# A change to a kernel

A Trainium2 kernel in raw Bass. Each change is traced through the code before it is run; then its result is given, and at the end why.

## The inputs

From the reference program:

~~~python
kernel_name = 'mk_decoder_preln_d2_seqx_r8_0bf1c4'
~~~

The reference program's inputs, by name, type and shape:

~~~text
x: float32 [2, 512, 128]
ctx_1024: float32 [2, 77, 128]
L0_attn_Wq: float32 [128, 128]
L0_attn_Wk: float32 [128, 128]
L0_attn_Wv: float32 [128, 256]
L0_attn_Wg: float32 [128, 256]
L0_attn_gk_w1: float32 [128, 16]
L0_attn_gk_w2: float32 [16, 128]
L0_attn_gk_b: float32 [128]
L0_attn_Wo: float32 [256, 128]
L0_attn_rms_w: float32 [64]
L0_xattn_in_proj_weight: float32 [384, 128]
L0_xattn_in_proj_bias: float32 [384]
L0_xattn_out_w: float32 [128, 128]
L0_xattn_out_b: float32 [128]
L0_ffn_ln1_weight: float32 [128]
L0_ffn_ln1_bias: float32 [128]
L0_ffn_ln2_weight: float32 [128]
L0_ffn_ln2_bias: float32 [128]
L0_ffn_qkv_weight: float32 [192, 128]
L0_ffn_proj_weight: float32 [128, 128]
L0_ffn_router_weight: float32 [8, 128]
L0_ffn_moe_w1: float32 [8, 128, 256]
L0_ffn_moe_w2: float32 [8, 256, 128]
L1_attn_wq: float32 [128, 1024]
L1_attn_wk: float32 [128, 1024]
L1_attn_wv: float32 [128, 1024]
L1_attn_wo: float32 [1024, 128]
L1_attn_rel_bias: float32 [32, 16]
L1_xattn_w_sim: float32 [384]
L1_xattn_b_sim: float32 [1]
L1_xattn_W_qv: float32 [512, 128]
L1_xattn_b_qv: float32 [128]
L1_ffn_W_in: float32 [128, 512]
L1_ffn_b_in: float32 [512]
L1_ffn_W_out: float32 [512, 128]
L1_ffn_b_out: float32 [128]
~~~

## The kernel

This version passes the check below. Parts that the changes do not touch are left out, as marked.

~~~python
from contextlib import ExitStack
import numpy as np
import concourse.bass as bass
from concourse import mybir
F32 = mybir.dt.float32
F16 = mybir.dt.float16
ALU = mybir.AluOpType
ACT = mybir.ActivationFunctionType
AX = mybir.AxisListType
P = 128
NT = 8
NG = 2
TG = 4
TOK = NT * P
S = TG * P
EPS = 1e-5
GH, GK, GV = 4, 32, 64
DV = GH * GV
# ... lines 19 to 22 left out
XH, XD, XS = 16, 8, 77
# ... lines 24 to 27 left out
GN = HG * XS
PIECE = -(-GN // 3)
PIECES = [(a, min(PIECE, GN - a)) for a in range(0, GN, PIECE)]
# ... lines 31 to 64 left out
def build(nc, x, cols, rows, wa, gk2, wb, wc, ctx_rows, cst, spread, of_head, onehot, rel_bias, w1, w2, twqkv, two, out):
    bias_dram = nc.dram_tensor("bias_rows", [TH, P, NREL], F32, kind="Internal").ap()
    stack = ExitStack()
    with stack:
# ... lines 69 to 72 left out
        banks = stack.enter_context(nc.psum_tensor("bank", [P, 8, 512], F32))
        bank = [banks[:, i, :] for i in range(8)]
# ... lines 75 to 83 left out
        spr = sb("spr", [XS, GN])
# ... lines 85 to 90 left out
        def col(name):
            return colp[:, COL[name]:COL[name] + 1]
        def row(name, n=P, parts=P):
            return rowp[0:parts, ROW[name]:ROW[name] + n]
        X = sb("X", [P, NT, P])
        XB = sb("XB", [P, NT, P])
        Y = sb("Y", [P, NT, P])
        Z = sb("Z", [P, NT, P])
        YT = sb("YT", [P, TOK])
# ... lines 100 to 108 left out
        VX = sb("VX", [XS, NG, P])
# ... lines 110 to 122 left out
        with ExitStack() as held:
# ... lines 124 to 142 left out
            V = gla("V", [P, NT, DV])
            SG = gla("SG", [P, NT, DV])
# ... lines 145 to 147 left out
            OB = gla("OB", [P, NT, DV])
# ... lines 149 to 152 left out
            OT = V[:, :, :].rearrange("p t d -> p (t d)").rearrange("p (n c) -> p n c", n=2)
        band = sb("band", [P, TH, BAND])
        with ExitStack() as held:
            def moe(name, shape, dtype=F32):
                return held.enter_context(nc.sbuf_tensor(name, shape, dtype))
            QT = moe("QT", [P, 2, TOK], F16)
# ... lines 159 to 237 left out
        sm = {n: sem(n) for n in names}
        block = stack.enter_context(nc.Block())
        @block.sync
        def _(sp):
# ... lines 242 to 254 left out
            sp.dma_start(spr[:, :], spread[:, 0:GN]).then_inc(sm["ld_d"], 16)
            for c, at, chunk, first, n in head_of_pair():
                sp.dma_start(inhead[at:at + n, c, :], of_head[first:first + n, chunk * XH:chunk * XH + HG]).then_inc(sm["ld_d"], 16)
            sp.dma_start(ctxr[:, :, :], ctx_rows.rearrange("b s d -> s b d")).then_inc(sm["ld_d"], 16)
# ... lines 259 to 262 left out
            sp.wait_ge(sm["x_done"], 2)
# ... lines 264 to 280 left out
            def pair_out(pair, u):
                src = two[bass.ds(pair * P, P), :].rearrange("(h p) c -> p h c", p=TD)
                for half in (slice(0, TD), slice(TD, P)):
                    sp.dma_start(wos[u][half, :, :], src).then_inc(sm[f"ts{u}"], 16)
            def stack_pair(done, u):
# ... lines 286 to 290 left out
                for h in range(2):
                    for half in (slice(0, TD), slice(TD, P)):
                        sp.dma_start(TK[u][half, :, h, :], RAWK[TD * h:TD * h + TD, :, :]).then_inc(sm[f"stack{u}"], 16)
# ... lines 294 to 314 left out
            for g in range(NG):
                sp.wait_ge(sm["x_done"], 10 + g + 1)
                sp.dma_start(outr[:, TG * g:TG * g + TG, :], X[:, TG * g:TG * g + TG, :]).then_inc(sm["st_out"], 16)
            sp.wait_ge(sm["ld_b"], 64)
            sp.wait_ge(sm["ld_d"], LD_D)
# ... lines 320 to 323 left out
        def _(pool):
# ... lines 325 to 335 left out
            gp.tensor_tensor(o, o, rmsc[:, :].to_broadcast([P, 2 * P]), ALU.mult).then_inc(sm["go_weight"], 1)
# ... lines 337 to 349 left out
            gp.tensor_tensor(halves[:, :], head[:, 0:XH // 2], head[:, XH // 2:XH], ALU.add).then_inc(sm["kx_ready"], 1)
            pool.wait_ge(sm["kx_ready"], 1)
            gp.tensor_tensor(inside[:, :], halves[:, 0:HG], halves[:, HG:2 * HG], ALU.add).then_inc(sm["kx_ready"], 1)
# ... lines 353 to 357 left out
            gp.tensor_tensor(KB[:, :], KB[:, :], KH[:, :], ALU.subtract).then_inc(sm["kx_ready"], 1)
            pool.wait_ge(sm["kx_ready"], 5)
            expand_keys(1)
            pool.wait_ge(sm["ld_d"], LD_D)
            for c, (_, n) in enumerate(PIECES):
                m = inhead[0:n, c, :].rearrange("p (h o) -> p h o", o=1).to_broadcast([n, HG, XD])
                gp.tensor_copy(HB[0:n, c, :].rearrange("p (h d) -> p h d", d=XD), m).then_inc(sm["vb_ready"], 1)
            def quantise_weights():
# ... lines 366 to 370 left out
                gp.tensor_scalar(WQ[:, :], WQ[:, :], MAGIC, None, ALU.add).then_inc(sm["wq_ready"], 1)
                pool.wait_ge(sm["wq_ready"], 2)
                gp.tensor_scalar(WQ[:, :], WQ[:, :], MAGIC, 127.0, ALU.subtract, ALU.min).then_inc(sm["wq_ready"], 1)
# ... lines 374 to 376 left out
            for g in range(NG):
                t = slice(TG * g, TG * g + TG)
                pool.wait_ge(sm["x_done"], 2 + g - 1)
                b = row("out_b").rearrange("p (o d) -> p o d", o=1).to_broadcast([P, TG, P])
                gp.tensor_tensor(XB[:, t, :], X[:, t, :], b, ALU.add).then_inc(sm["xb_ready"], 1)
            def split_weights(name, e, u):
# ... lines 383 to 386 left out
                gp.tensor_tensor(dst[:, 1, :], w, dst[:, 0, :], ALU.subtract).then_inc(sm[f"{name}_split"], 1)
# ... lines 388 to 396 left out
            for g in range(NG):
                t = slice(TG * g, TG * g + TG)
                pool.wait_ge(sm["h2_ready"], g + 1)
                gp.tensor_tensor(X[:, t, :], X[:, t, :], H2[:, t, :], ALU.add).then_inc(sm["xh_ready"], 1)
# ... lines 401 to 424 left out
            def split_part(i, u, part):
# ... lines 426 to 429 left out
                else:
                    pool.wait_ge(sm["tw_split"], (i * 2 + u) * 2 + 1)
                    gp.tensor_tensor(WP[u][:, 1, :], w, WP[u][:, 0, :], ALU.subtract).then_inc(sm["tw_split"], 1)
# ... lines 433 to 436 left out
            def t5_step(i, n, s, last):
                if on(s, LAG, last):
# ... lines 439 to 443 left out
                    gp.tensor_tensor(x_tile, x_tile, OS[:, r % 2, :], ALU.add).then_inc(sm["to_ready"], 1)
# ... lines 445 to 457 left out
            for g in range(NG):
                t = slice(TG * g, TG * g + TG)
                pool.wait_ge(sm["x_done"], 8 + g - 1)
                b = row("b_qv").rearrange("p (o d) -> p o d", o=1).to_broadcast([P, TG, P])
                gp.tensor_tensor(XB[:, t, :], X[:, t, :], b, ALU.add).then_inc(sm["xb_ready"], 1)
            for g in range(NG):
                t = slice(TG * g, TG * g + TG)
                pool.wait_ge(sm["x_done"], 10 + g - 1)
                b = row("b_out").rearrange("p (o d) -> p o d", o=1).to_broadcast([P, TG, P])
                gp.tensor_tensor(XB[:, t, :], X[:, t, :], b, ALU.add).then_inc(sm["xb_ready"], 1)
        @block.scalar
        def _(act):
            sc = nc.scalar
            count = [0]
            def link(ins):
                count[0] += 1
                ins.then_inc(sm["act_c"], 1)
                act.wait_ge(sm["act_c"], count[0])
            eps, one = konst[:, 0:1], konst[:, 1:2]
            def rstd_of(n, g):
                t = slice(TG * g, TG * g + TG)
                act.wait_ge(sm["ln_var"], nth_norm(n, g))
                link(sc.activation(lnv[:, t], mv[:, t, 1], ACT.Ln, bias=eps))
                sc.activation(rstd[:, t], lnv[:, t], ACT.Exp, scale=-0.5).then_inc(sm["ln_rstd"], 1)
            def take_yt(m, g, scale=None, bias=None):
                act.wait_ge(sm["ln_tp"], 2 * m + g + 1)
                dst = YT[:, S * g:S * g + S]
                if scale is None:
                    ins = sc.copy(dst, bank[6 + g][:, :])
                else:
                    ins = sc.activation(dst, bank[6 + g][:, :], ACT.Identity, bias=bias, scale=scale)
                ins.then_inc(sm["ln_yt"], 1)
            act.preload_act_table_set("natural_log_exp_and_others")
            act.wait_ge(sm["konst_ready"], 2)
            for g in range(NG):
                rstd_of(0, g)
            for g in range(NG):
                take_yt(0, g)
            for g in range(NG):
                act.wait_ge(sm["h1_mm"], g + 1)
                sc.copy(H1[:, S * g:S * g + S], bank[4 + g][0:LR, :]).then_inc(sm["h1_ready"], 1)
            for g in range(NG):
                c = slice(S * g, S * g + S)
# ... lines 501 to 503 left out
                sc.activation(LA[:, c], LA[:, c], ACT.Ln, bias=one).then_inc(sm["l_ready"], 1)
            act.wait_ge(sm["ld_a"], 48)
            act.wait_ge(sm["vx_ready"], 1)
            sc.activation(KB[:, :], bank[7][:, 0:NG * XS], ACT.Identity, bias=col("bk")).then_inc(sm["kb_ready"], 1)
            act.wait_ge(sm["bias_mm"], 1)
            sc.copy(biasr[:, :], bank[6][0:TH, :]).then_inc(sm["bias_ready"], 1)
            act.wait_ge(sm["konst_ready"], KONST)
            for g in range(NG):
                c = slice(S * g, S * g + S)
# ... lines 513 to 516 left out
                sc.activation(E0[:, c], G[:, c], ACT.Exp, scale=1 / 16).then_inc(sm["e_ready"], 1)
            act.wait_ge(sm["qs_ready"], 1)
            for h in range(GH):
                r = slice(GK * h, GK * h + GK)
                sc.copy(QX[r, 0:TG, h, :], QS[r, 0:S].rearrange("p (t c) -> p t c", c=P)).then_inc(sm["qx_ready"], 1)
            for g in range(NG):
                act.wait_ge(sm["kp_tp"], g + 1)
                sc.copy(KPT[:, TG * g:TG * g + TG, :], bank[4 + g][:, :].rearrange("p (t c) -> p t c", c=P)).then_inc(sm["kpt_ready"], 1)
                if g == 0:
                    act.preload_act_table_set("silu_and_others")
# ... lines 527 to 533 stand in the diff
                act.wait_ge(sm["vg_mm"], t + 1)
                sc.copy(V[:, t, :], bank[6 + t % 2][:, 0:DV])
                sc.activation(SG[:, t, :], bank[6 + t % 2][:, DV:2 * DV], ACT.Silu).then_inc(sm["vg_ready"], 1)
            act.preload_act_table_set("natural_log_exp_and_others")
            def rms_of(g):
                c = slice(TG * GH * g, TG * GH * (g + 1))
                act.wait_ge(sm["ss_ready"], g + 1)
                link(sc.activation(SL[:, c], SS[:, c], ACT.Ln, bias=eps, scale=1 / GV))
                sc.activation(SR[:, c], SL[:, c], ACT.Exp, scale=-0.5).then_inc(sm["sr_ready"], 1)
# ... lines 543 to 575 stand in the diff
                a = P if i < TG else 0
                sc.copy(QKV[:, i, a:192], bank[i % 4][:, a:192]).then_inc(sm["qkv_ready"], 1)
            def take_att(g):
                act.wait_ge(sm["att_mm"], g + 1)
                sc.copy(ATT[:, S * g:S * g + S], bank[4 + g][:, :]).then_inc(sm["att_ready"], 1)
            rstd_of(2, 1)
            take_yt(2, 0, col("ln1w"), col("ln1b"))
            rstd_of(3, 1)
            for i in range(TG):
                take_qkv(i)
            take_yt(2, 1, col("ln1w"), col("ln1b"))
# ... lines 587 to 592 left out
            for g in range(NG):
                rstd_of(4, g)
            for g in range(NG):
                take_yt(3, g, col("ln2w"), col("ln2b"))
            for g in range(NG):
                c = slice(S * g, S * g + S)
                act.wait_ge(sm["ln_yt"], 6 + g + 1)
                sc.copy(YM[:, 0, c], YT[:, c]).then_inc(sm["ym_hi"], 1)
# ... lines 601 to 603 left out
            with act.Fori(0, NE // 2) as i:
                for u in range(2):
                    n = (i * 2 + u) * 4
                    act.wait_ge(sm["eo_mm"], (i * 2 + u) * 2 - 2 + 4)
                    def high(j):
                        act.wait_ge(sm["gel_ready"], n + j + 1 + 4)
                        fb, half = j // 2, j % 2
                        sc.copy(HID[u][:, 0, fb, S * half:S * half + S], HF[:, j, :]).then_inc(sm["hid_hi"], 1)
# ... lines 612 to 620 left out
            sc.copy(WIN[:, :], bank[2][:, :]).then_inc(sm["win_ready"], 1)
            for g in range(NG):
                rstd_of(5, g)
            for g in range(NG):
                act.wait_ge(sm["ln_tp"], 2 * 4 + g + 1)
                sc.copy(YP[:, 0, S * g:S * g + S], bank[6 + g][:, :]).then_inc(sm["ym_hi"], 1)
            def high_part(i, j, u, banks=2):
                kind, g = PROJECTIONS[j]
                act.wait_ge(sm["pj_mm"], i + j + 1)
                src, c = bank[JOB_BANKS[j % banks]][:, 0:2 * P], slice(2 * P * g, 2 * P * g + 2 * P)
                if kind == "v":
                    ins = sc.copy(TV[u][:, 2 * g:2 * g + 2, :, 0, :], src.rearrange("p (t h d) -> p t h d", h=2, d=TD))
                else:
                    ins = sc.copy((RAWQ if kind == "q" else RAWK)[:, 0, c], src)
# ... lines 635 to 637 left out
            def t5_step(i, n, s, last):
# ... lines 639 to 644 left out
                if on(s, 6, last):
# ... lines 646 to 649 left out
                    sc.copy(CTT[:, r % 2, :], bank[4][:, 0:P]).then_inc(sm["ctt_ready"], 1)
                if on(s, 2, last):
# ... lines 652 to 655 left out
                    sc.activation(PE_[:, r % 2, :], SN[:, r % 2, :], ACT.Exp, bias=nmx[:, r % 2:r % 2 + 1], scale=-1.0,
# ... lines 657 to 663 left out
                if on(s, 3, last):
                    r = s - 3
                    act.wait_ge(sm["tt_mm"], n - 2)
                    sc.copy(PT1[:, r % 4, :], bank[2 + r % 2][:, :]).then_inc(sm["pt1_ready"], 1)
                if last and s == NORM_STEP + 2:
                    rstd_of(6, 0)
            t5_steps(act, t5_step)
            act.wait_ge(sm["rj_mm"], 1)
            sc.activation(rowj[:, :], bank[0][0:1, 0:NG * XS], ACT.Identity, bias=row("b_sim", 1, 1)).then_inc(sm["rj_ready"], 1)
            rstd_of(6, 1)
            for g in range(NG):
                take_yt(5, g)
# ... lines 676 to 680 left out
            for g in range(NG):
                sc.activation(eb[:, TG * g:TG * g + TG], M[:, TG * g:TG * g + TG], ACT.Exp, bias=nmb[:, g:g + 1]).then_inc(sm["eb_ready"], 1)
            for g in range(NG):
                act.wait_ge(sm["ast_mm"], g + 1)
                sc.copy(AST[:, g, :], bank[(2, 6)[g]][0:XS, :]).then_inc(sm["ast_ready"], 1)
            for g in range(NG):
                act.wait_ge(sm["hq_mm"], g + 1)
                sc.copy(HQ[:, S * g:S * g + S], bank[g][:, :]).then_inc(sm["hq_copied"], 1)
            for g in range(NG):
                rstd_of(7, g)
            act.preload_act_table_set("gelu_and_others")
            act.wait_ge(sm["sc_x_ready"], 1)
            for g in range(NG):
                for j in range(FB):
                    n = 4 * g + j
                    act.wait_ge(sm["hm_mm"], n + 1)
                    sc.activation(HT[:, j, S * g:S * g + S], bank[n % 4][:, :], ACT.Gelu, bias=col(f"bin{j}"),
                                  scale=sgel[:, j:j + 1]).then_inc(sm["ht_ready"], 1)
        @block.tensor
        def _(pe):
            mm = nc.tensor.matmul
            def tr(out_, in_, n=P):
                return nc.tensor.transpose(out_, in_, ident[0:n, 0:n])
            def keep_busy(b, n):
                for _ in range(n):
                    mm(bank[b][:, 2 * P:3 * P], ones[:, :], ones[:, :], start=True, stop=True)
            def norm_half(n, src, g):
                pe.wait_ge(sm["ln_y"], nth_norm(n, g))
                for t in range(TG):
                    ins = tr(bank[6 + g][:, P * t:P * t + P], src[:, TG * g + t, :])
                ins.then_inc(sm["ln_tp"], 1)
            def norm_t(n, m, src, spare=None, between=0):
                for g in range(NG):
                    if g and spare is not None:
                        keep_busy(spare, between)
                    norm_half(n, src, g)
            def wA_(name, n):
                return wA[:, WA[name]:WA[name] + n]
            def wB_(name, n, off=0):
                return wB[:, WB[name] + off:WB[name] + off + n]
            pe.wait_ge(sm["ld_cs"], 16)
            norm_t(0, 0, Y)
            pe.wait_ge(sm["ld_a"], 48)
            for g in range(NG):
                pe.wait_ge(sm["ln_yt"], g + 1)
                mm(bank[4 + g][0:LR, :], wA_("gk1", LR), YT[:, S * g:S * g + S], start=True, stop=True).then_inc(sm["h1_mm"], 1)
# ... lines 727 to 730 left out
            mm(bank[7][:, 0:NG * XS], wB_("in", P, P), wB_("ctxT", NG * XS), start=True, stop=True).then_inc(sm["kv_x_mm"], 1)
            for b in range(NG):
                ins = mm(bank[7][0:XS, 2 * P + P * b:3 * P + P * b], wB_("ctxT", XS, XS * b), wB_("in", P, 2 * P), start=True, stop=True)
            ins.then_inc(sm["kv_x_mm"], 1)
            for g in range(NG):
                c = slice(S * g, S * g + S)
                mm(bank[g][:, :], wA_("q", P), YT[:, c], start=True, stop=True)
                mm(bank[2 + g][:, :], wA_("k", P), YT[:, c], start=True, stop=True).then_inc(sm["qk_mm"], 1)
# ... lines 739 to 744 left out
            for t in range(2):
                mm(bank[6 + t][:, :], YT[:, P * t:P * t + P], wA_("vg", 2 * DV), start=True, stop=True).then_inc(sm["vg_mm"], 1)
            for g in range(NG):
                pe.wait_ge(sm["kp_ready"], g + 1)
                for t in range(TG):
                    ins = tr(bank[4 + g][:, P * t:P * t + P], KP[:, S * g + P * t:S * g + P * t + P])
                ins.then_inc(sm["kp_tp"], 1)
            def gla_a(i):
                pe.wait_ge(sm["qx_ready"], GH * (i // TG + 1))
                pe.wait_ge(sm["kp_ready"], 2)
                if i >= 2:
                    pe.wait_ge(sm["am_ready"], i - 1)
                for r in range(2):
                    ins = mm(bank[i % 2][CH * r:CH * r + CH, 0:DV], KC[:, P * i + CH * r:P * i + CH * r + CH],
                             QX[:, i, :, CH * r:CH * r + CH], start=True, stop=True)
                ins.then_inc(sm["a_mm"], 1)
            def gla_kv(i):
                pe.wait_ge(sm["kpt_ready"], i // TG + 1)
                pe.wait_ge(sm["vg_ready"], i + 1)
                for r in range(2):
# ... lines 765 to 771 left out
                    mm(bank[2 + r][:, 0:DV], KPT[CH * r:CH * r + CH, i, :], V[CH * r:CH * r + CH, i, :],
                       start=True, stop=True).then_inc(sm["kv_mm"], 1)
            def gla_o(i):
                pe.wait_ge(sm["kpt_ready"], 2)
                pe.wait_ge(sm["am_ready"], i + 1)
                if i >= 2:
                    pe.wait_ge(sm["ob_ready"], i - 1)
# ... lines 779 to 782 left out
                             start=(h == 0), stop=False, skip_group_check=True)
                for r in range(2):
                    c = 2 * i + r
                    if c % CB == 0:
                        continue
                    pe.wait_ge(sm["st_ready"], c // CB * (CB - 1) + c % CB)
                    ins = mm(o[CH * r:CH * r + CH, 0:DV], QP[:, CH * c:CH * c + CH], ST[:, c % 4, :],
                             start=False, stop=True, skip_group_check=True)
                ins.then_inc(sm["o_mm"], 1)
# ... lines 792 to 797 stand in the diff
                gla_kv(i)
                if i + 3 < NT:
# ... lines 800 to 839 stand in the diff
                    for j in range(XH // HG):
                        r = slice(HR * j, HR * j + HR)
                        ins = mm(bank[j][:, 0:GN], QT[r, q_part, P * i:P * i + P], KX[r, k_part, i // TG, :, :].rearrange("p h s -> p (h s)"),
                                 start=(k == 0), stop=(k == 2))
                ins.then_inc(sm["s_mm"], 1)
            def ctx_o(i):
                pe.wait_ge(sm["ct_ready"], i + 1)
                if i == TG:
                    pe.wait_ge(sm["x_done"], 2 + 1)
                mm(bank[7][:, P * (i % TG):P * (i % TG) + P], CT[:, i % 2, :], wB_("out", P), start=True, stop=True).then_inc(sm["co_mm"], 1)
            def piece_t(i, c):
                a, n = PIECES[c]
                px = PX[:, i % 2, :, :].rearrange("p h s -> p (h s)")
                for j in range(XH // HG):
                    ins = tr(bank[4 + c % 2][0:n, P * j:P * j + P], px[:, GN * j + a:GN * j + a + n])
                ins.then_inc(sm["pt_mm"], 1)
            def times_values(i, c, into, weights):
                n = PIECES[c][1]
                for j in range(XH // HG):
# ... lines 859 to 885 stand in the diff
                for c in range(len(PIECES)):
                    pe.wait_ge(sm["pt_ready"], 3 * i + c + 1)
                    times_values(i, c, 0, values)
                for c in range(len(PIECES)):
                    ins = times_values(i, c, P, HB)
                ins.then_inc(sm["xo_mm"], 1)
            ctx_o(NT - 1)
            def qkv(g):
                pe.wait_ge(sm["ln_yt"], 4 + g + 1)
                for i in range(TG * g, TG * g + TG):
# ... lines 896 to 898 left out
                    mm(bank[i % 4][:, a:192], YT[:, P * i:P * i + P], wB_("qkv", 192 - a, a), start=True, stop=True).then_inc(sm["qkv_mm"], 1)
            def attended_t(g):
                for t in range(TG):
                    ins = tr(bank[4 + g][:, P * t:P * t + P], AT[:, TG * g + t, :])
                ins.then_inc(sm["att_mm"], 1)
            def attended_out(g):
                pe.wait_ge(sm["att_ready"], g + 1)
                for t in range(TG):
                    ins = mm(bank[g][:, P * t:P * t + P], ATT[:, S * g + P * t:S * g + P * t + P], wB_("proj", P), start=True, stop=True)
                ins.then_inc(sm["pr_mm"], 1)
            keep_busy(5, 10)
            norm_half(3, Z, 0)
            qkv(0)
            keep_busy(5, 4)
            norm_half(3, Z, 1)
# ... lines 914 to 918 left out
            keep_busy(5, 14)
# ... lines 920 to 922 left out
            keep_busy(5, 13)
            norm_t(4, 3, Z, 5, 5)
            for i in range(NT):
                if i % TG == 0:
                    pe.wait_ge(sm["ln_yt"], 6 + i // TG + 1)
                ins = mm(bank[2][:, NE * i:NE * i + NE], YT[:, P * i:P * i + P], wB_("router", NE), start=True, stop=True)
# ... lines 929 to 932 left out
            def hidden(e, u):
                pe.wait_ge(sm["w1_split"], e * 2 + 2)
                for j in range(4):
                    fb, half = j // 2, j % 2
                    pe.wait_ge(sm["gel_ready"], e * 4 + j + 1)
                    for k, (x_part, w_part) in enumerate(PRODUCTS):
                        ins = mm(bank[(0, 1, 3, 4)[j]][:, :], w1p[u][:, w_part, P * fb:P * fb + P],
                                 YM[:, x_part, S * half:S * half + S], start=(k == 0), stop=(k == 2))
                    ins.then_inc(sm["hid_mm"], 1)
            def expert_out(e, u):
                pe.wait_ge(sm["w2_split"], e * 2 + 2)
                pe.wait_ge(sm["hid_lo"], e * 4 + 4 + 4)
                for half in range(2):
                    pe.wait_ge(sm["acc_ready"], e * 2 + half + 1)
                    for t in range(TG):
                        for k, (h_part, w_part) in enumerate(PRODUCTS):
                            for fb in range(2):
                                ins = mm(bank[5 + half][:, P * t:P * t + P], HID[u][:, h_part, fb, S * half + P * t:S * half + P * t + P],
# ... lines 951 to 961 left out
            for j in range(FB):
                ins = tr(bank[2][:, P * j:P * j + P], WQ[:, P * j:P * j + P])
            ins.then_inc(sm["wqt_mm"], 1)
            norm_t(5, 4, Y)
            pe.wait_ge(sm["ln_yt"], 10)
            def project(base, j, u, banks=2):
                kind, g = PROJECTIONS[j]
                o = bank[JOB_BANKS[j % banks]]
                if kind == "v":
                    for t in range(2):
                        tok = P * (2 * g + t)
                        for k, (x_part, w_part) in enumerate(PRODUCTS):
                            ins = mm(o[:, P * t:P * t + P], YP[:, x_part, tok:tok + P], WP[u][:, w_part, 2 * P:3 * P], start=(k == 0), stop=(k == 2))
                else:
                    w = P * "qk".index(kind)
                    for k, (x_part, w_part) in enumerate(PRODUCTS):
# ... lines 978 to 985 left out
            def t5_step(i, n, s, last):
                if on(s, 3, last):
# ... lines 988 to 991 left out
                    for kt in range(TG):
                        ins = tr(bank[2 + r % 2][:, P * kt:P * kt + P], PE_[:, r % 2, P * kt:P * kt + P])
# ... lines 994 to 1033 left out
            mm(bank[0][0:1, 0:NG * XS], col("ws2"), wB_("ctxT", NG * XS), start=True, stop=True).then_inc(sm["rj_mm"], 1)
# ... lines 1035 to 1089 left out
            for g in range(NG):
                pe.wait_ge(sm["zq_ready"], g + 1)
                for t in range(TG):
                    ins = tr(bank[6 + g][:, P * t:P * t + P], Z[:, TG * g + t, :])
# ... lines 1094 to 1102 left out
            keep_busy(6, 9)
# ... lines 1104 to 1114 left out
        def _(dve):
            vv = nc.vector
            count = [0]
            def link(ins):
                count[0] += 1
                ins.then_inc(sm["dve_c"], 1)
                dve.wait_ge(sm["dve_c"], count[0])
            def norm_stats(n, g, src):
                for i in range(TG * g, TG * g + TG):
                    ins = vv.bn_stats(stats[:, i, :], src[:, i, :])
                link(ins)
                for i in range(TG * g, TG * g + TG):
                    ins = vv.bn_aggr(mv[:, i, :], stats[:, i, :])
                ins.then_inc(sm["ln_var"], 1)
            def norm_rows(n, g, src, dst):
                dve.wait_ge(sm["ln_rstd"], nth_norm(n, g))
                for i in range(TG * g, TG * g + TG):
                    ins = vv.tensor_scalar(dst[:, i, :], src[:, i, :], mv[:, i, 0:1], rstd[:, i:i + 1], ALU.subtract, ALU.mult)
                ins.then_inc(sm["ln_y"], 1)
            def norm(n, src, dst, ready):
                for g in range(NG):
                    ready(g)
                    norm_stats(n, g, src)
                for g in range(NG):
                    norm_rows(n, g, src, dst)
            def residual(g, src, b, stage, mult=None):
                t = slice(TG * g, TG * g + TG)
                o = bank[b][:, :].rearrange("p (t c) -> p t c", c=P)
                if mult is None:
                    ins = vv.tensor_tensor(X[:, t, :], o, src[:, t, :], ALU.add)
                else:
                    ins = vv.scalar_tensor_tensor(X[:, t, :], o, mult, src[:, t, :], ALU.mult, ALU.add)
                ins.then_inc(sm["x_done"], 1)
            norm(0, X, Y, lambda g: dve.wait_ge(sm["ld_x"], 32))
            dve.wait_ge(sm["ld_a"], 48)
            for g in range(NG):
                dve.wait_ge(sm["gl_mm"], g + 1)
                vv.tensor_scalar(U[:, S * g:S * g + S], bank[4 + g][:, :], col("gk_b"), None, ALU.add).then_inc(sm["u_ready"], 1)
# ... lines 1153 to 1156 left out
            vv.tensor_tensor(VX[:, :, :], bank[7][0:XS, 2 * P:4 * P].rearrange("p (b d) -> p b d", b=NG), bv, ALU.add).then_inc(sm["vx_ready"], 1)
            dve.wait_ge(sm["konst_ready"], KONST)
            for g in range(NG):
                c = slice(S * g, S * g + S)
                k = slice(CB * g, CB * g + CB)
                dve.wait_ge(sm["l_ready"], g + 1)
                link(vv.scalar_tensor_tensor(U[:, c], U[:, c], 0.0, LA[:, c], ALU.min, ALU.subtract))
                link(vv.tensor_tensor_scan(G[:, c], reset[:, c], U[:, c], 0.0, ALU.mult, ALU.add))
                g3 = G[:, c].rearrange("p (k s) -> p k s", s=CH)
                mid = g3[:, :, CH // 2 - 1:CH // 2]
                vv.tensor_tensor(dG[:, k].rearrange("p (k o) -> p k o", o=1), g3[:, :, CH - 1:CH], mid, ALU.subtract)
                vv.tensor_tensor(GC[:, c].rearrange("p (k s) -> p k s", s=CH), g3, mid.to_broadcast([P, CB, CH]), ALU.subtract).then_inc(sm["g_ready"], 1)
            for g in range(NG):
                c = slice(S * g, S * g + S)
# ... lines 1171 to 1178 left out
            def gla_mask(i):
# ... lines 1180 to 1182 left out
                for r in range(2):
                    rows_ = slice(CH * r, CH * r + CH)
                    m = cs[rows_, CS["causal"]:CS["causal"] + CH].rearrange("p (o c) -> p o c", o=1).to_broadcast([CH, GH, CH])
                    a = bank[i % 2][rows_, 0:DV].rearrange("p (h c) -> p h c", c=CH)
                    ins = vv.tensor_tensor(AM[rows_, i % 2, :, CH * r:CH * r + CH], a, m, ALU.mult)
                ins.then_inc(sm["am_ready"], 1)
            def gla_state(i):
                for r in range(2):
# ... lines 1191 to 1198 left out
                    bd = cs[:, CS["bd"]:CS["bd"] + DV]
                    if c % CB == 0:
                        ins = vv.tensor_tensor(dst, bank[2 + r][:, 0:DV], bd, ALU.mult)
                    else:
                        link(vv.tensor_tensor(KVM[:, :], bank[2 + r][:, 0:DV], bd, ALU.mult))
                        ins = vv.scalar_tensor_tensor(dst, ST[:, c % 4, :], E0[:, CH * c + CH - 1:CH * c + CH], KVM[:, :], ALU.mult, ALU.add)
                    ins.then_inc(sm["st_ready"], 1)
                    n_ = c // CB * (CB - 1) + c % CB + 1
                    dve.wait_ge(sm["st_ready"], n_)
            def head_sums(g):
# ... lines 1209 to 1224 stand in the diff
                for c, (_, n) in enumerate(PIECES):
# ... lines 1226 to 1249 stand in the diff
                if i >= 2:
                    dve.wait_ge(sm["co_mm"], i - 1)
                vv.tensor_tensor(CT[:, i % 2, :], bank[6][:, 0:P], rc[:, :], ALU.mult).then_inc(sm["ct_ready"], 1)
            def subtract_max(i):
                if i >= 2:
                    dve.wait_ge(sm["pt_mm"], 3 * (i - 1))
                dve.wait_ge(sm["s_mm"], i + 1)
                s4 = banks[:, 0:XH // HG, 0:GN].rearrange("p j (h s) -> p j h s", s=XS)
                link(vv.tensor_reduce(mx[:, :].rearrange("p (j h) -> p j h", h=HG), s4, AX.X, ALU.max))
                m = mx[:, :].rearrange("p (j h o) -> p j h o", h=HG, o=1).to_broadcast([P, XH // HG, HG, XS])
                ins = vv.tensor_tensor(PX[:, i % 2, :, :].rearrange("p (j h) s -> p j h s", h=HG), s4, m, ALU.subtract)
                ins.then_inc(sm["px_sub"], 1)
            def weight_scales(part):
                if part == 0:
                    dve.wait_ge(sm["ld_c"], 16)
                    link(vv.tensor_reduce(amw[:, :], wC[:, :].rearrange("p (j d) -> p j d", d=P), AX.X, ALU.max, apply_absolute_value=True))
                    link(vv.tensor_scalar(amw[:, :], amw[:, :], 1e-8, None, ALU.max))
                elif part == 1:
                    link(vv.reciprocal(scw[:, :], amw[:, :]))
                    link(vv.tensor_scalar(scw[:, :], scw[:, :], 127.0, None, ALU.mult))
                    vv.tensor_scalar(inw[:, :], amw[:, :], 1 / 127.0, None, ALU.mult).then_inc(sm["ws_ready"], 1)
# ... lines 1271 to 1281 stand in the diff
                    norm_stats(2, 0, X)
                if i == TG + 1:
                    dve.wait_ge(sm["co_mm"], TG)
                    dve.wait_ge(sm["xb_ready"], 1)
                    residual(0, XB, 7, 1)
                if i >= 1:
# ... lines 1288 to 1294 stand in the diff
            ctx_norm(NT - 1)
            dve.wait_ge(sm["co_mm"], NT)
            dve.wait_ge(sm["xb_ready"], 2)
            residual(1, XB, 7, 1)
            dve.wait_ge(sm["x_done"], 4)
            norm_stats(2, 1, X)
            norm_rows(3, 0, Y, Z)
            norm_rows(2, 1, X, Y)
            dve.wait_ge(sm["ln_y"], nth_norm(2, 1))
            norm_stats(3, 1, Y)
            norm_rows(3, 1, Y, Z)
# ... lines 1306 to 1312 left out
            link(vv.tensor_reduce(SC[:, :, :, :].rearrange("p s j h -> p (s j h)"), PR[:, :, :, :].rearrange("p s j (h d) -> p (s j h) d", d=XD), AX.X, ALU.add))
            link(vv.tensor_tensor(SM[:, :, :], SC[:, 0, :, :], SC[:, 1, :, :], ALU.max))
            for s in range(2):
                ins = vv.tensor_tensor(SC[:, s, :, :], SC[:, s, :, :], SM[:, :, :], ALU.subtract)
            ins.then_inc(sm["sc_ready"], 1)
            dve.wait_ge(sm["se_ready"], 1)
            link(vv.tensor_tensor(SM[:, :, :], SC[:, 0, :, :], SC[:, 1, :, :], ALU.add))
# ... lines 1320 to 1330 left out
            vv.tensor_tensor(AT[:, TG:NT, :], AT[:, TG:NT, :], A1[:, :, :], ALU.add).then_inc(sm["at_ready"], 1)
            def expert_input(g):
                t = slice(TG * g, TG * g + TG)
                dve.wait_ge(sm["pr_mm"], g + 1)
                vv.tensor_tensor(H2[:, t, :], bank[g][:, :].rearrange("p (t c) -> p t c", c=P), Y[:, t, :], ALU.add).then_inc(sm["h2_ready"], 1)
                dve.wait_ge(sm["h2_ready"], g + 1)
            norm(4, H2, Z, expert_input)
            for g in range(NG):
                c = slice(S * g, S * g + S)
                dve.wait_ge(sm["ym_hi"], g + 1)
                vv.tensor_tensor(YM[:, 1, c], YT[:, c], YM[:, 0, c], ALU.subtract).then_inc(sm["ym_ready"], 1)
            dve.sem_inc(sm["hid_lo"], 4)
            def hidden_low(e, u):
                for j in range(4):
                    fb, half = j // 2, j % 2
                    dve.wait_ge(sm["hid_hi"], e * 4 + j + 1)
                    o = HID[u][:, :, fb, S * half:S * half + S]
                    vv.tensor_tensor(o[:, 1, :], HF[:, j, :], o[:, 0, :], ALU.subtract).then_inc(sm["hid_lo"], 1)
# ... lines 1349 to 1352 left out
            vv.tensor_tensor(lg[:, :, :], r3, b1(gm[:, :]), ALU.subtract).then_inc(sm["lg_ready"], 1)
            dve.wait_ge(sm["le_ready"], 1)
            link(vv.tensor_reduce(gs[:, :], lg[:, :, :], AX.X, ALU.add))
# ... lines 1356 to 1365 left out
            link(vv.tensor_tensor(cmpg[:, :, :, :], cmpg[:, :, :, :], cmpe[:, :, :, :], ALU.add))
            link(vv.tensor_reduce(rank[:, :, :].rearrange("p t e -> p (t e)"), cmpg[:, :, :, :].rearrange("p t a b -> p (t a) b"), AX.X, ALU.add))
# ... lines 1368 to 1370 left out
            def gated_sum(e, u, halves=(0, 1)):
                for half in halves:
                    dve.wait_ge(sm["eo_mm"], e * 2 + half + 1 + 4)
                    dve.wait_ge(sm["acc_ready"], e * 2 + half + 1)
                    for t in range(TG):
                        n = TG * half + t
                        ins = vv.scalar_tensor_tensor(X[:, n, :], bank[5 + half][:, P * t:P * t + P],
                                                      gate[:, e, n:n + 1], X[:, n, :], ALU.mult, ALU.add)
# ... lines 1379 to 1387 left out
            dve.sem_inc(sm["x_done"], 1)
            norm_stats(5, 0, X)
            gated_sum(NE - 1, 1, (1,))
            dve.wait_ge(sm["acc_ready"], 2 * NE + 2)
            dve.sem_inc(sm["x_done"], 1)
            dve.wait_ge(sm["x_done"], 4 + 2)
            norm_stats(5, 1, X)
            for g in range(NG):
                norm_rows(5, g, X, Y)
            for g in range(NG):
                c = slice(S * g, S * g + S)
                dve.wait_ge(sm["ym_hi"], NG + g + 1)
                vv.tensor_tensor(YP[:, 1, c], bank[6 + g][:, :], YP[:, 0, c], ALU.subtract).then_inc(sm["ln_yt"], 1)
            def low_part(i, j, u, banks=2):
                kind, g = PROJECTIONS[j]
                dve.wait_ge(sm["pj_hi"], i + j + 1)
                src, c = bank[JOB_BANKS[j % banks]][:, 0:2 * P], slice(2 * P * g, 2 * P * g + 2 * P)
# ... lines 1405 to 1409 left out
                vv.tensor_tensor(lo, src, hi, ALU.subtract).then_inc(sm["pj_ready"], 1)
            for j in range(JOBS):
                low_part(0, j, 0, 4)
            def t5_step(i, n, s, last):
# ... lines 1414 to 1436 left out
                if on(s, 4, last):
# ... lines 1438 to 1441 left out
                    vv.tensor_tensor(PT2[:, r % 4, :], bank[2 + r % 2][:, :], PT1[:, r % 4, :], ALU.subtract).then_inc(sm["pt2_ready"], 1)
# ... lines 1443 to 1449 left out
            dve.sem_inc(sm["x_done"], 2)
# ... lines 1451 to 1454 left out
            dve.wait_ge(sm["x_done"], 6 + 2)
# ... lines 1456 to 1459 left out
            for g in range(NG):
# ... lines 1461 to 1466 left out
                vv.tensor_tensor(AS[:, t, :], s3, per_tile(M[:, t], TG), ALU.subtract).then_inc(sm["as_sub"], 1)
# ... lines 1468 to 1478 left out
            def context_times_norm(g):
# ... lines 1480 to 1482 left out
                vv.tensor_tensor(HP[:, c], bank[g][:, :], YT[:, c], ALU.mult).then_inc(sm["hq_ready"], 1)
# ... lines 1484 to 1488 left out
            for g in range(NG):
                qv = WB["qv"]
                vv.scalar_tensor_tensor(W0[:, g, :], wB[:, qv + 3 * P:qv + 4 * P], hb[:, g:g + 1], wB[:, qv:qv + P], ALU.mult, ALU.add).then_inc(sm["w0_ready"], 1)
            context_times_norm(1)
            def bi_residual(g):
# ... lines 1494 to 1496 left out
                dve.wait_ge(sm["x_done"], 8 + g + 1)
# ... lines 1498 to 1507 left out
            vv.tensor_reduce(amx[:, 0:1], Y[:, :, :].rearrange("p t d -> p (t d)"), AX.X, ALU.max, apply_absolute_value=True).then_inc(sm["ax_ready"], 1)
            steps(0, 4)
            vv.tensor_scalar(sgel[:, :], inw[:, 0:FB], inx[:, 0:1], None, ALU.mult).then_inc(sm["sc_x_ready"], 1)
            for g in range(NG):
                t = slice(TG * g, TG * g + TG)
                link(vv.tensor_scalar(Z[:, t, :], Y[:, t, :], scx[:, 0:1], MAGIC, ALU.mult, ALU.add))
                vv.tensor_scalar(Z[:, t, :], Z[:, t, :], MAGIC, 32767.0, ALU.subtract, ALU.min).then_inc(sm["zq_ready"], 1)
# ... lines 1515 to 1524 left out
            for k in range(2 * NG):
                h = HT[:, :, 2 * P * k:2 * P * k + 2 * P]
                link(vv.tensor_scalar(h, h, scx[:, 1:2], MAGIC, ALU.mult, ALU.add))
                vv.tensor_scalar(h, h, MAGIC, 32767.0, ALU.subtract, ALU.min).then_inc(sm["hq2_ready"], 1)
# ... lines 1529 to 1539 left out
LD_D = 16 * (2 + len(list(head_of_pair())))
# ... lines 1541 to 1568 left out
    before = np.arange(NE)[None, :] < np.arange(NE)[:, None]
# ... lines 1570 to 1623 left out
~~~

## The check

Each version is built for the chip and then run in the instruction-level simulator with its race detector on. The run must end, and the outputs must be finite and agree with the reference within bounds. A version can fail by a data race, a semaphore race, a deadlock, NaN or inf, wrong values, a read of memory that it has not written, or a refusal by the build. The simulator fills memory that was never written with NaN and refuses most reads of bytes that still belong to an earlier tile.

## Change 1, to the kernel above

~~~diff
--- before.py
+++ after.py
@@ -527,7 +527,6 @@
             def take_o(t):
                 act.wait_ge(sm["o_mm"], t + 1)
                 sc.activation(SQ[:, t, :], bank[4 + t % 2][:, 0:DV], ACT.Square).then_inc(sm["sq_ready"], 1)
-                sc.copy(OB[:, t, :], bank[4 + t % 2][:, 0:DV]).then_inc(sm["ob_ready"], 1)
             for t in range(NT):
                 if t >= 3:
                     take_o(t - 3)
@@ -543,33 +542,38 @@
             def take_ot(g):
                 act.wait_ge(sm["ot_mm"], g + 1)
                 for half in range(2):
-                    b = (0, 1, 3, 6)[2 * g + half]
+                    b = (6, 7, 5, 7)[2 * g + half]
                     ins = sc.copy(OT[:, half, S * g:S * g + S], bank[b][:, :])
                 ins.then_inc(sm["ot_ready"], 1)
+            def query_high(g):
+                act.wait_ge(sm["qt_mm"], g + 1)
+                sc.activation(QT[:, 0, S * g:S * g + S], bank[(4, 7)[g]][:, :], ACT.Identity, bias=col("bq")).then_inc(sm["qt_hi"], 1)
+            rms_of(0)
             take_o(NT - 3)
-            rms_of(0)
             take_o(NT - 2)
+            take_ot(0)
             take_o(NT - 1)
+            rstd_of(1, 0)
+            take_yt(1, 0)
             rms_of(1)
-            take_ot(0)
+            query_high(0)
             take_ot(1)
-            for g in range(NG):
-                rstd_of(1, g)
-            for g in range(NG):
-                take_yt(1, g)
-            for g in range(NG):
-                act.wait_ge(sm["qt_mm"], g + 1)
-                sc.activation(QT[:, 0, S * g:S * g + S], bank[4 + g][:, :], ACT.Identity, bias=col("bq")).then_inc(sm["qt_hi"], 1)
             for i in range(NT):
                 act.wait_ge(sm["px_sub"], i + 1)
                 sc.activation(PX[:, i % 2, :, :], PX[:, i % 2, :, :], ACT.Exp, scale=XD ** -0.5).then_inc(sm["px_ready"], 1)
                 if i == NT - 1:
                     rstd_of(2, 0)
+                if i == 1:
+                    take_yt(1, 1)
                 for c, (_, n) in enumerate(PIECES):
                     act.wait_ge(sm["pt_mm"], 3 * i + c + 1)
                     if i >= 2:
                         act.wait_ge(sm["xo_mm"], i - 1)
                     sc.copy(PT[0:n, i % 2, c, :], bank[4 + c % 2][0:n, :]).then_inc(sm["pt_ready"], 1)
+                    if i == 0 and c == 1:
+                        rstd_of(1, 1)
+                    if i == 1 and c == 1:
+                        query_high(1)
             rstd_of(3, 0)
             def take_qkv(i):
                 act.wait_ge(sm["qkv_mm"], i + 1)
@@ -792,6 +796,28 @@
             def gla_vg(t):
                 pe.wait_ge(sm["vg_ready"], t - 1)
                 mm(bank[6 + t % 2][:, :], YT[:, P * t:P * t + P], wA_("vg", 2 * DV), start=True, stop=True).then_inc(sm["vg_mm"], 1)
+            def gla_t(g):
+                pe.wait_ge(sm["og_ready"], g + 1)
+                for half in range(2):
+                    b = (6, 7, 5, 7)[2 * g + half]
+                    for t in range(TG):
+                        ins = tr(bank[b][:, P * t:P * t + P], OB[:, TG * g + t, P * half:P * half + P])
+                ins.then_inc(sm["ot_mm"], 1)
+            def gla_out(g):
+                pe.wait_ge(sm["go_weight"], 1)
+                pe.wait_ge(sm["ot_ready"], g + 1)
+                for t in range(TG):
+                    for half in range(2):
+                        ins = mm(bank[6][:, P * t:P * t + P], OT[:, half, S * g + P * t:S * g + P * t + P],
+                                 wA_("o", 2 * P)[:, P * half:P * half + P], start=(half == 0), stop=(half == 1))
+                ins.then_inc(sm["go_mm"], 1)
+            def spread_values():
+                pe.wait_ge(sm["ld_d"], LD_D)
+                pe.wait_ge(sm["am_ready"], NT)
+                for c, (a, n) in enumerate(PIECES):
+                    ins = mm(bank[c // 2][0:n, 2 * P * (c % 2):2 * P * (c % 2) + 2 * P], spr[:, a:a + n], VX[:, :, :].rearrange("p b d -> p (b d)"),
+                             start=True, stop=True)
+                ins.then_inc(sm["vs_mm"], 1)
             gla_a(0)
             gla_vg(2)
             for i in range(NT):
@@ -800,40 +826,20 @@
                     gla_vg(i + 3)
                 if i + 1 < NT:
                     gla_a(i + 1)
+                if i == NT - 1:
+                    gla_t(0)
+                    spread_values()
+                    gla_out(0)
                 gla_o(i)
-            def gla_t(g):
-                pe.wait_ge(sm["og_ready"], g + 1)
-                for half in range(2):
-                    b = (0, 1, 3, 6)[2 * g + half]
-                    for t in range(TG):
-                        ins = tr(bank[b][:, P * t:P * t + P], OB[:, TG * g + t, P * half:P * half + P])
-                ins.then_inc(sm["ot_mm"], 1)
-            gla_t(0)
-            gla_t(1)
-            pe.wait_ge(sm["go_weight"], 1)
-            for g in range(NG):
-                pe.wait_ge(sm["ot_ready"], g + 1)
-                b = (2, 7)[g]
-                for t in range(TG):
-                    for half in range(2):
-                        ins = mm(bank[b][:, P * t:P * t + P], OT[:, half, S * g + P * t:S * g + P * t + P],
-                                 wA_("o", 2 * P)[:, P * half:P * half + P], start=(half == 0), stop=(half == 1))
-                ins.then_inc(sm["go_mm"], 1)
-            pe.wait_ge(sm["ld_d"], LD_D)
-            for c, (a, n) in enumerate(PIECES):
-                ins = mm(bank[c // 2][0:n, 2 * P * (c % 2):2 * P * (c % 2) + 2 * P], spr[:, a:a + n], VX[:, :, :].rearrange("p b d -> p (b d)"),
-                         start=True, stop=True)
-            ins.then_inc(sm["vs_mm"], 1)
-            keep_busy(5, 20)
-            norm_t(1, 1, Y)
             def queries(g):
                 pe.wait_ge(sm["ln_yt"], 2 + g + 1)
-                mm(bank[4 + g][:, :], wB_("in", P), YT[:, S * g:S * g + S], start=True, stop=True).then_inc(sm["qt_mm"], 1)
+                mm(bank[(4, 7)[g]][:, :], wB_("in", P), YT[:, S * g:S * g + S], start=True, stop=True).then_inc(sm["qt_mm"], 1)
             def xs(i):
                 if i % TG == 0:
                     pe.wait_ge(sm["qt_ready"], i // TG + 1)
                 if i == 0:
                     pe.wait_ge(sm["kx_ready"], 6)
+                    pe.wait_ge(sm["vb_ready"], 2 * len(PIECES))
                 else:
                     pe.wait_ge(sm["px_sub"], i)
                 for k, (q_part, k_part) in enumerate(PRODUCTS):
@@ -859,27 +865,31 @@
                     ins = mm(bank[6][HR * j:HR * j + HR, into:into + P], weights[0:n, c, HR * j % weights.shape[2]:HR * j % weights.shape[2] + HR],
                              PT[0:n, i % 2, c, P * j:P * j + P], start=(c == 0), stop=(c == 2))
                 return ins
+            norm_half(1, Y, 0)
             queries(0)
-            queries(1)
-            keep_busy(7, 16)
+            gla_t(1)
             xs(0)
-            keep_busy(7, 20)
+            gla_out(1)
             for i in range(NT):
                 if i + 1 < NT:
                     xs(i + 1)
-                if i == 0:
-                    keep_busy(7, 6)
+                if i == 1:
+                    norm_half(1, Y, 1)
                 pe.wait_ge(sm["px_ready"], i + 1)
-                if i == 0:
-                    pe.wait_ge(sm["qt_ready"], 2)
-                else:
+                if i >= 1:
                     pe.wait_ge(sm["pt_ready"], 3 * i)
                 piece_t(i, 0)
                 piece_t(i, 1)
-                if i >= 1:
+                if i == 1:
+                    queries(1)
+                    pe.wait_ge(sm["ct_ready"], 1)
+                if i == 2:
+                    pe.wait_ge(sm["qt_ready"], 2)
+                    ctx_o(0)
+                if i >= 2:
                     ctx_o(i - 1)
                 if i == 0:
-                    pe.wait_ge(sm["vb_ready"], 2 * len(PIECES))
+                    pe.wait_ge(sm["x_done"], 2)
                 pe.wait_ge(sm["pt_ready"], 3 * i + 1)
                 piece_t(i, 2)
                 values = VB[:, :, P * (i // TG):P * (i // TG) + P]
@@ -1209,16 +1219,17 @@
                 dve.wait_ge(sm["sq_ready"], TG * g + TG)
                 vv.tensor_reduce(SS[:, TG * GH * g:TG * GH * (g + 1)], SQ[:, TG * g:TG * g + TG, :].rearrange("p t (h d) -> p (t h) d", d=GV),
                                  AX.X, ALU.add).then_inc(sm["ss_ready"], 1)
+            def gate_out(t):
+                dve.wait_ge(sm["sq_ready"], t + 1)
+                dve.wait_ge(sm["vg_ready"], t + 1)
+                vv.tensor_tensor(OB[:, t, :], bank[4 + t % 2][:, 0:DV], SG[:, t, :], ALU.mult).then_inc(sm["ob_ready"], 1)
             def head_norm(g):
                 t = slice(TG * g, TG * g + TG)
                 dve.wait_ge(sm["sr_ready"], g + 1)
+                dve.wait_ge(sm["ob_ready"], TG * g + TG)
                 o = OB[:, t, :].rearrange("p t (h d) -> p (t h) d", d=GV)
                 sr = SR[:, TG * GH * g:TG * GH * (g + 1)].rearrange("p (h o) -> p h o", o=1).to_broadcast([P, TG * GH, GV])
-                link(vv.tensor_tensor(o, o, sr, ALU.mult))
-            def gate_out(g):
-                t = slice(TG * g, TG * g + TG)
-                dve.wait_ge(sm["vg_ready"], TG * g + TG)
-                vv.tensor_tensor(OB[:, t, :], OB[:, t, :], SG[:, t, :], ALU.mult).then_inc(sm["og_ready"], 1)
+                vv.tensor_tensor(o, o, sr, ALU.mult).then_inc(sm["og_ready"], 1)
             def value_blocks():
                 dve.wait_ge(sm["ld_d"], LD_D)
                 dve.wait_ge(sm["vs_mm"], 1)
@@ -1226,24 +1237,28 @@
                     v = bank[c // 2][0:n, 2 * P * (c % 2):2 * P * (c % 2) + 2 * P].rearrange("p (g h d) -> p g h d", h=HG, d=XD)
                     m = inhead[0:n, c, :].rearrange("p (o h e) -> p o h e", o=1, e=1).to_broadcast([n, NG * XH // HG, HG, XD])
                     vv.tensor_tensor(VB[0:n, c, :].rearrange("p (g h d) -> p g h d", h=HG, d=XD), v, m, ALU.mult).then_inc(sm["vb_ready"], 1)
+            def gla_residual(g):
+                dve.wait_ge(sm["go_mm"], g + 1)
+                residual(g, X, 6, 0)
+                dve.wait_ge(sm["x_done"], g + 1)
             gla_mask(0)
             for i in range(NT):
                 gla_state(i)
                 if i + 1 < NT:
                     gla_mask(i + 1)
-                if i == NT - 3:
+                if i >= 1:
+                    gate_out(i - 1)
+                if i == TG:
                     head_sums(0)
-                if i == NT - 1:
+                if i == NT - 2:
                     head_norm(0)
+            gla_residual(0)
+            norm_stats(1, 0, X)
+            value_blocks()
+            norm_rows(1, 0, X, Y)
             head_sums(1)
-            gate_out(0)
+            gate_out(NT - 1)
             head_norm(1)
-            gate_out(1)
-            def gla_residual(g):
-                dve.wait_ge(sm["go_mm"], g + 1)
-                residual(g, X, (2, 7)[g], 0)
-                dve.wait_ge(sm["x_done"], g + 1)
-            norm(1, X, Y, gla_residual)
             def ctx_norm(i):
                 dve.wait_ge(sm["xo_mm"], i + 1)
                 link(vv.reciprocal(rc[:, :], bank[6][:, P:2 * P]))
@@ -1271,11 +1286,11 @@
             def query_low(g):
                 dve.wait_ge(sm["qt_hi"], g + 1)
                 c = slice(S * g, S * g + S)
-                vv.scalar_tensor_tensor(QT[:, 1, c], bank[4 + g][:, :], col("bq"), QT[:, 0, c], ALU.add, ALU.subtract).then_inc(sm["qt_ready"], 1)
-            value_blocks()
+                vv.scalar_tensor_tensor(QT[:, 1, c], bank[(4, 7)[g]][:, :], col("bq"), QT[:, 0, c], ALU.add, ALU.subtract).then_inc(sm["qt_ready"], 1)
             query_low(0)
             subtract_max(0)
-            query_low(1)
+            gla_residual(1)
+            norm_stats(1, 1, X)
             for i in range(NT):
                 if i == NT - 1:
                     dve.wait_ge(sm["x_done"], 3)
@@ -1288,7 +1303,11 @@
                     ctx_norm(i - 1)
                 if i + 1 < NT:
                     subtract_max(i + 1)
-                weight_scales(i)
+                if i == 0:
+                    norm_rows(1, 1, X, Y)
+                if i == 1:
+                    query_low(1)
+                weight_scales(i - 2)
             norm_rows(2, 0, X, Y)
             dve.wait_ge(sm["ln_y"], nth_norm(2, 0))
             norm_stats(3, 0, Y)
~~~

### Trace

1. Hunks in order.
 - ACT `take_o`: the copy into OB goes; banks 4/5, `ob_ready`.
 - ACT `take_ot`: banks (6,7,5,7). `query_high` uses banks 4/7. `rms_of`, `take_o`, `take_ot`, `rstd_of(1,·)` and `take_yt(1,·)` are reordered, the group 1 parts of the last two moving into the context loop.
 - PE: `gla_t`, `gla_out` (bank 6) and `spread_values` (banks 0/1, `am_ready`) are defined earlier. Group 0 runs inside trip 7, before `gla_o(7)`.
 - PE: `queries` on banks 4/7; `xs(0)` also waits `vb_ready`; four `keep_busy` calls go; the context loop is rearranged.
 - DVE: `gate_out(t)` reads PSUM and increments `ob_ready`; `head_norm` now increments `og_ready`; residual on bank 6.
 - DVE: `value_blocks`, `norm_rows(1,1)` and `query_low(1)` move; `weight_scales(i - 2)`.

2. Does the new owner of `ob_ready` leave `gla_o` able to overwrite a live bank? `gla_o(i)` waits `ob_ready >= i-1`, so `gate_out(i-2)` has read bank 4+i%2. That in turn waited `sq_ready`, so ACT had read it too. For i=7, `gate_out(5)` runs at DVE trip 6. The ACT read and DVE read of one bank are ordered by `sq_ready`, so there is no collision.

3. Does the GLA loop deadlock? PE trip i needs `gate_out(i-2)`, issued in DVE trip i-1, which needs `take_o(i-2)` at ACT t=i+1. That ACT trip needs only `gla_o(i-2)`, and the earlier `vg_mm` i+1 comes from PE trip i-3. At DVE trip 4, `head_sums(0)` needs `sq_ready` 4: `take_o(3)` at ACT t=6, after `gla_o(3)`. At DVE trip 6, `head_norm(0)` needs `sr_ready` 1; ACT reaches `rms_of(0)` after t=7, which needs `take_o(4)` and `vg_mm` 8 from PE trip 4. No cycle appears.

4. PE trip 7: `gla_kv(7)`, `gla_t(0)`, `spread_values`, `gla_out(0)`, `gla_o(7)`. `gla_t(0)` writes banks 6 and 7; their last readers are the V/SG copies of t=6 and 7. `gla_kv` waited `vg_ready` 8, and ACT is strict FIFO. Spread writes banks 0 and 1 after `am_ready` 8, so both last masks have read them; VX was written earlier on DVE. `gla_out(0)` needs `ot_ready` 1; ACT gets there after `take_o(6)`, needing `gla_o(6)`, already issued. It does not wait on `gla_o(7)`.

5. OT aliases V. Does `take_ot(0)` destroy V[7] before `gla_o(7)`? V is 8 tiles of 256, 2048 columns. OT half 0, group 0 is columns 0-511 (tiles 0, 1); half 1 is 1024-1535 (tiles 4, 5). Tiles 6 and 7 belong to group 1. The products on tiles 0, 1, 4, 5 precede `gla_t(0)` on PE, where the Trainium skill (TensorE page) states matmuls complete in program order. Group 1 waits `ot_mm` 2, behind `gla_o(7)`. Closed.

6. Bank 6 is busiest. `gla_residual(0)` reads it before `norm_rows(1,0)`. `norm_half(1,Y,0)` waits that `ln_y`, then writes it; `take_yt(1,0)` reads it, and `queries(0)` waits `ln_yt` 3. `gla_out(1)` follows and sets `go_mm` 2; `gla_residual(1)` reads. The first `times_values` is behind `pe.wait_ge(sm["x_done"], 2)`. Every transfer has an edge.

7. Banks 4, 5, 7 for group 1. `queries(0)` writes bank 4; `gate_out(6)` precedes the `ln_y` already awaited. `gla_t(1)` writes bank 5 after `og_ready` 2, behind `gate_out(7)`, and bank 7 after `take_ot(0)`. ACT reads both in `take_ot(1)` before its first `px_ready`, so `piece_t(0,1)` on bank 5 is safe. `query_low(0)` precedes `subtract_max(0)`, hence `px_ready` 1, so `piece_t(0,0)` on bank 4 is safe.

8. Tail of GLA, for deadlock: DVE does residual 0, stats, values, rows, `head_sums(1)`, `gate_out(7)`, `head_norm(1)`. ACT does `take_o(7)`, `rstd_of(1,0)`, `take_yt(1,0)`, `rms_of(1)`. PE does `gla_o(7)`, `norm_half`, `queries(0)`, `gla_t(1)`. Each wait points backwards. Then `query_high(0)`, `query_low(0)`, `xs(0)`, `take_ot(1)`, `gla_out(1)`, residual 1 also proceed. `xs(0)` overwrites banks 0 and 1 after `vb_ready` 6, three Pool plus three DVE increments.

9. Context trips 0 and 1. Trip 0: ACT copies c=0 and c=1, then `rstd_of(1,1)` has `ln_var` 4 from before the DVE loop. DVE does `subtract_max(1)`, then `norm_rows(1,1)`. Trip 1: `norm_half(1,Y,1)` writes bank 7; ACT `take_yt(1,1)` wants `ln_tp` 4 and gives `ln_yt` 4. PE transposes c=0 and c=1 (`pt_mm` 5), then `queries(1)` on bank 7. ACT `query_high(1)` comes after those two copies, with `qt_mm` 2. DVE does `ctx_norm(0)`, `subtract_max(2)`, `query_low(1)`. PE's `ct_ready` 1 protects bank 6 for `times_values(1)`. No circular wait.

10. Trip 2 on: `qt_ready` 2 comes before `ctx_o(0)` writes bank 7, so `query_low(1)` has read it. `ctx_o(1)` waits `ct_ready` 2, produced without any `co_mm`. `ctx_norm(2)` at DVE trip 3 needs `co_mm` 1, from PE trip 2. `xs(4)` at PE trip 3 has `qt_ready` 2. At trip 5 residual 0 waits `co_mm` 4 from PE trip 4, before `ctx_o(4)`. The last trip keeps the old form.

11. `weight_scales(i - 2)` gets -2 and -1 first, matching neither branch, then 0 and 1 at trips 2 and 3. `ws_ready` is therefore only later, still before the `xb_ready` wait of trip 5. Norm order stays (1,0), (1,1), (2,0) for `ln_var`, `ln_rstd` and `ln_y`, so the counts hold.

12. Values: OB becomes o*SG, then times SR; SQ still comes from raw o, so the product is the old one. `head_norm` waits `ob_ready` for its same-engine read, which the Vector page of the Trainium skill says is required.

13. QT is allocated after the GLA stack closes, so it may cover GLA bytes. Could `query_high(0)` hit live data? It waits `qt_mm` 1, behind `gla_o(7)`; still live then are OB, SR and OT in V. V comes after many omitted GLA allocations, while QT follows only `band`. The deciding addresses, and where VB and PX live, are left out. Nothing printed shows an overlap; this stays the residual risk.

14. No fault follows from printed lines. The riskiest new access is the bank 6 reuse at the first `times_values`, closed by `pe.wait_ge(sm["x_done"], 2)`; the early QT write into possibly shared space is the remaining doubt. The forecast is a pass, with a data race as the alternative.

Verdict before the run: it passes the check (chance of passing: 75 in 100).

### Result

The version passed the check. It also gave the right result on a Trainium2 chip.

## Why change 1 passed

A near version failed with a data race:

~~~text
PsumBankConflict: PSUM bank conflict (core 0): PE WRITE(bank) and the earlier DVE READ(bank) both use PSUM bank 6, partitions 0-31, and nothing orders them: the earlier instruction is DVE instruction #133 and engine PE is only synchronized with DVE instructions through #131.
Prior Instruction I-5839 : DVE TensorTensor wait:S[dve_c]>=25 out=[dt.float32@CT_set:[[256, 128], [1, 128]]] in=[dt.float32@bank_set+3072:[[4096, 128], [1, 128]], dt.float32@rc_set:[[128, 128], [1, 128]]] op=AluOpType.mult  update:S[ct_ready]++1
[cut]
~~~

From that version to this one:

~~~diff
--- before.py
+++ after.py
@@ -883,4 +883,5 @@
                 if i == 1:
                     queries(1)
+                    pe.wait_ge(sm["ct_ready"], 1)
                 if i == 2:
                     pe.wait_ge(sm["qt_ready"], 2)
~~~

The easiest place to break was bank 6 in context trip 1. `ctx_norm(0)` reads `bank[6][:, 0:P]` into CT and increments `ct_ready`; `times_values(1, ...)` then overwrites bank 6 on PE. Before the change, `ctx_o(i - 1)` ran from trip 1, and its `pe.wait_ge(sm["ct_ready"], i + 1)` also ordered that overwrite. The change delays `ctx_o(0)` to trip 2, because bank 7 is now used in trip 1 for the second norm half and `queries(1)`. The matmul moved, so its wait had to be restated: `pe.wait_ge(sm["ct_ready"], 1)` right after `queries(1)`.

The near version lacks exactly that line. Its message names the DVE multiply that writes CT (`update:S[ct_ready]++1`) as the earlier read, and a PE write of bank 6 with PE synchronised only through DVE #131, not #133. The PE instruction is not printed; it is likely the first product of `times_values(1, ...)`. From trip 2 on, `ctx_o` again precedes `times_values` and waits for `ct_ready`.

The rule comes from the message, and the Trainium skill's PSUM page agrees: two engines on one bank and quadrant must be ordered. The other reuses of bank 6, from `gla_t(0)` to trip 0, are chained by `vg_ready`, `ot_ready`, `go_mm`, `ln_y`, `ln_yt` and `x_done`. The chip run passed; the near version on a chip is not run.

The trace in hindsight. The forecast was right. Step 9 decided it: "PE's `ct_ready` 1 protects bank 6 for `times_values(1)`", which the near version confirms. Step 14 ranked another reuse, `x_done` 2 at trip 0, as riskiest and passed over that line.

Step 3 is false for its last trip: "`take_o(i-2)` at ACT t=i+1" gives t=8 for i=7, but the loop ends at t=7. `take_o(5)` stands after the loop, behind `rms_of(0)`, which needs `ss_ready` 1 from DVE trip 4, so no cycle forms.

Step 13's list "still live then are OB, SR and OT in V" lacks SG: `rms_of(1)` needs only `head_sums(1)`, which precedes `gate_out(NT - 1)`. That step rested on left-out allocations; the passing run reports no such conflict in the simulator.

To carry over. When a consumer such as `ctx_o(0)` is moved later in an engine's program, list what else its wait protected, and check that each earlier overwrite of the same PSUM bank still has a wait on the last reader.
